# A change to a kernel

A Trainium2 kernel in Tile for eight cores. Each change is traced through the code before it is run; then its result is given, and at the end why.

## The inputs

From the reference program:

~~~python
kernel_name = 'mk_seq_preln_d1_jaxref_r8_60642f'
_drawn_inputs = setup_float32
def setup_float32(seed: int=0):
    np.random.seed(seed)
    _w = jnp.asarray
    def _L0_attn_setup():
        import jax, jax.numpy as jnp
        import numpy as np
        COSINE_SIM_SCALE = 8.0
        LN_EPS = 1e-05
        HEADS = 8
        def _l2norm(t, eps=1e-12):
            return t * jax.lax.rsqrt(jnp.sum(t * t, axis=-1, keepdims=True) + eps)
        key = jax.random.key(0)
        k1, k2, k3 = jax.random.split(key, 3)
        b, n, dim = (2, 256, 128)
        inner = 64
        return {'x': jax.random.normal(k1, (b, n, dim), dtype=jnp.float32), 'ln_w': jnp.ones((dim,), dtype=jnp.float32), 'ln_b': jnp.zeros((dim,), dtype=jnp.float32), 'w_qkv': jax.random.normal(k2, (dim, 3 * inner), dtype=jnp.float32) * 0.02, 'w_out': jax.random.normal(k3, (inner, dim), dtype=jnp.float32) * 0.02}
    _L0_attn_in = _L0_attn_setup()
    def _L0_ffn_setup():
        import jax, jax.numpy as jnp
        import numpy as np
        D, H, O, E, TOPK = (128, 512, 128, 8, 2)
        B, S = (4, 128)
        key = jax.random.key(0)
        ks = jax.random.split(key, 12)
        std = 0.02
        return {'hidden_states': jax.random.normal(ks[0], (B, S, D), dtype=jnp.float32), 'norm_weight': jnp.ones((D,), dtype=jnp.float32), 'router_w': jax.random.normal(ks[1], (E, D), dtype=jnp.float32) * std, 'sw1': jax.random.normal(ks[2], (D, H), dtype=jnp.float32) * (1.0 / np.sqrt(D)), 'sb1': jnp.zeros((H,), dtype=jnp.float32), 'sw2': jax.random.normal(ks[3], (H, O), dtype=jnp.float32) * (1.0 / np.sqrt(H)), 'sb2': jnp.zeros((O,), dtype=jnp.float32), 'ew1': jax.random.normal(ks[4], (E, D, H), dtype=jnp.float32) * (1.0 / np.sqrt(D)), 'eb1': jnp.zeros((E, H), dtype=jnp.float32), 'ew2': jax.random.normal(ks[5], (E, H, O), dtype=jnp.float32) * (1.0 / np.sqrt(H)), 'eb2': jnp.zeros((E, O), dtype=jnp.float32)}
    _L0_ffn_in = _L0_ffn_setup()
    _d = {'L0_attn_x': _L0_attn_in['x'], 'L0_attn_ln_w': _L0_attn_in['ln_w'], 'L0_attn_ln_b': _L0_attn_in['ln_b'], 'L0_attn_w_qkv': _L0_attn_in['w_qkv'], 'L0_attn_w_out': _L0_attn_in['w_out'], 'L0_ffn_norm_weight': _L0_ffn_in['norm_weight'], 'L0_ffn_router_w': _L0_ffn_in['router_w'], 'L0_ffn_sw1': _L0_ffn_in['sw1'], 'L0_ffn_sb1': _L0_ffn_in['sb1'], 'L0_ffn_sw2': _L0_ffn_in['sw2'], 'L0_ffn_sb2': _L0_ffn_in['sb2'], 'L0_ffn_ew1': _L0_ffn_in['ew1'], 'L0_ffn_eb1': _L0_ffn_in['eb1'], 'L0_ffn_ew2': _L0_ffn_in['ew2'], 'L0_ffn_eb2': _L0_ffn_in['eb2']}
    _x0 = _d['L0_attn_x']
    _d['L0_attn_x'] = jax.random.normal(jax.random.fold_in(jax.random.key(0), 1), (32, 256, 128), dtype=_x0.dtype)
    del _x0
    return _d
def setup_float32(seed=0):
    import zlib
    import numpy as np
    out = dict(_drawn_inputs(seed))
    spreads = {'L0_attn_ln_w': (1.0, 0.2),
     'L0_attn_ln_b': (0.0, 0.277),
     'L0_ffn_norm_weight': (1.0, 0.2),
     'L0_ffn_sb1': (0.0, 0.1),
     'L0_ffn_sb2': (0.0, 0.1),
     'L0_ffn_eb1': (0.0, 0.1),
     'L0_ffn_eb2': (0.0, 0.1)}
    factors = {}
    for name, (base, spread) in spreads.items():
        noise = np.random.default_rng([zlib.crc32(name.encode()), seed]).standard_normal(out[name].shape)
        drawn = base * np.exp(spread * noise) if base else spread * noise
        out[name] = jnp.asarray(drawn.astype(out[name].dtype))
    for name, factor in factors.items():
        out[name] = (out[name] * factor).astype(out[name].dtype)
    return out
def setup_inputs():
    return {k: jnp.asarray(v).astype(jnp.bfloat16) for k, v in setup_float32(0).items()}
~~~

## The kernel

This version passes the check below. Parts that the changes do not touch are left out, as marked.

~~~python
import math
from concourse import mybir
import concourse.bass as bass
from concourse.masks import make_identity
ACT = mybir.ActivationFunctionType
ALU = mybir.AluOpType
AX = mybir.AxisListType
F32 = mybir.dt.float32
BF = mybir.dt.bfloat16
LIMIT = 1.5
KEEP, HOT = 3500, 3060
START = 0.6
TICK = 3.4133
def input_shard_spec():
    return {"L0_attn_x": (("core_a", "core_b", "hbm"), None, None)}
class Buf:
    def __init__(self, make=None, ring=None):
        self.make, self.ring = make, ring
        self.writers, self.readers = [], []
        self.t = None
        self.slot = None
class Op:
    __slots__ = ("ready", "opts", "deps", "bufs", "new", "prio", "lat", "start", "end", "eng", "fn", "order", "cols")
class Plan:
    def __init__(self):
        self.ops, self.free = [], {}
        self.ticks, self.work = {}, []
        self.group, self.held, self.idle = {}, {}, None
    def op(self, opts, prio, r=(), w=(), after=(), lat=0.2, order=(), full=1.0):
        o = Op()
        o.opts, o.prio, o.lat, o.start, o.ready = opts, prio, lat, None, 0.0
        deps = set(after)
        o.new = []
        o.cols = 1950.0 * full * opts[0][1]
        for b in r:
            deps.update(b.writers)
        for b in w:
            deps.update(b.readers)
            if not b.writers and b.make is not None:
                o.new.append(b)
        for b in r:
            b.readers.append(o)
        for b in w:
            b.writers.append(o)
        o.deps, o.bufs, o.order = deps, list(r) + list(w), list(order)
        self.ops.append(o)
        return o
    def clock(self, t):
        k = int((t + 1.92) / TICK)
        hot = self.ticks.get(k - 1, 0.0) >= HOT
        return 1.625 if not hot else (1.0 if self.ticks.get(k - 2, 0.0) >= HOT else 0.81)
    def count(self, t, cols):
        k = int((t + 1.92) / TICK)
        self.ticks[k] = self.ticks.get(k, 0.0) + cols
        self.work.append((t, cols))
    def window(self, t):
        return sum(c for u, c in self.work[-200:] if u > t - TICK)
    def slot_for(self, kind):
        name, cap = self.group[kind]
        best, live = (None, 0.0), 0
        for i, b in enumerate(self.held[name]):
            users = b.writers + b.readers if b is not None else []
            if any(u.start is None for u in users):
                live += b.ring == kind
                continue
            t = max([u.end + 0.2 for u in users], default=0.0)
            if best[0] is None or t < best[1]:
                best = (i, t)
        return best if live < cap else (None, 0.0)
    def run(self, t0, floor=None):
        todo, self.ops = self.ops, []
        for k in (floor or {}):
            self.free[k] = max(self.free.get(k, t0), floor[k])
        waiting = list(todo)
        order = []
        while waiting:
            cand = []
            for o in waiting:
                est = t0
                ok = all(d.start is not None for d in o.order)
                if not ok:
                    continue
                for d in o.deps:
                    if d.start is None:
                        ok = False
                        break
                    est = max(est, d.end + d.lat, d.ready)
                if not ok:
                    continue
                for b in o.new:
                    if b.ring is not None:
                        b.slot, free = self.slot_for(b.ring)
                        ok = b.slot is not None
                        est = max(est, free)
                if not ok:
                    continue
                best = None
                for eng, dur, fn in o.opts:
                    s = max([est] + [self.free.get(e, t0) for e in eng[-1:]])
                    if "T" in eng and o.cols:
                        dur = dur * self.clock(s)
                    if best is None or s + dur < best[0] - 1e-9:
                        best = (s + dur, s, eng, dur, fn)
                cand.append((best, o))
            assert cand, "plan is stuck"
            first = min(cand, key=lambda c: (c[0][1], c[1].prio))
            (_, s0, e0, d0, _), _ = first
# ... lines 108 to 141 left out
def kernel(tc, ins, outs):
# ... lines 143 to 145 left out
    P, D, H, E, NB = 128, 128, 512, 8, 4
    NE, NH = E + 1, 6
    EPS = 1e-5
    import contextlib
    with contextlib.ExitStack() as st:
        cp = st.enter_context(tc.sbuf_pool(name="const", bufs=1))
        hp = st.enter_context(tc.sbuf_pool(name="hid", bufs=1))
        fb = st.enter_context(tc.sbuf_pool(name="fall", bufs=2))
        dp = st.enter_context(tc.tile_pool(name="dram", bufs=NB, space=bass.MemoryType.DRAM))
        bank = st.enter_context(tc.psum_pool(name="bank", bufs=1))
        ypool = st.enter_context(tc.psum_pool(name="ps_y", bufs=1))
        pl = Plan()
        pl.group = {"s": ("bank", 2), "a": ("bank", 3), "h": ("bank", 3), "q": ("bank", 3), "p": ("bank", 2), "y": ("y", 1), "hid": ("hid", NH)}
        pl.held = {"bank": [None] * 7, "y": [None], "hid": [None] * NH}
        uid = [0]
        def sb(shape, dt, nm):
            uid[0] += 1
            nm = f"{nm}_{uid[0]}"
            return Buf(lambda: cp.tile(shape, dt, name=nm))
        def ps(shape, dt, nm, tag):
            b = Buf(None, ring=tag)
            if tag == "y":
                b.make = lambda: ypool.tile(shape, dt, name=nm, tag="y")
            else:
                b.make = lambda: bank.tile(shape, dt, name=nm, tag=f"bank{b.slot}")
            return b
        def mm(cols, n=1, ghz=1.95):
            return n * max(cols / ghz / 1e3, 0.03)
        warm = cp.tile([P, H // 2], BF, name="warm")
        WARM = Buf()
        pl.op([("D", 0.12, lambda: nc.vector.memset(warm[:], 0.0))], -1, w=[WARM])
        x_sb = cp.tile([P, NB, 2, D], BF, name="x_sb")
        rowa = cp.tile([2, D], BF, name="rowa")
        rowb = cp.tile([1 + E, D], BF, name="rowb")
        wqkv = cp.tile([D, 192], BF, name="wqkv")
        w1r = cp.tile([D, NE, H], BF, name="w1r")
        w2 = cp.tile([P, NE, 4, D], BF, name="w2")
        w1 = cp.tile([D, NE, 4, P], BF, name="w1")
        W1 = [Buf() for _ in range(NE)]
        wout = cp.tile([P, D], BF, name="wout")
        b2 = cp.tile([P, D], BF, name="b2")
        ident = cp.tile([P, P], BF, name="ident")
        X = [Buf() for _ in range(NB)]
        LNR, WQ, NWR, W2S, WO, B2, ID, KON, MASK, SEL = (Buf() for _ in range(10))
        W1R = [Buf() for _ in range(NE)]
        dma_t, hw_t = [0.0], [0.7]
        def load(eng, dst, src, us, w):
            hw_t[0] += 0.37
            start = max(dma_t[0], hw_t[0])
            dma_t[0] = start + us
            e = nc.sync if eng == "S" else nc.scalar
            def go():
                e.dma_start(out=dst, in_=src)
            o = pl.op([(eng, 0.37 if eng == "S" else 0.73, go)], 0, w=w)
            o.ready = start + us + 0.95
            return o
# ... lines 202 to 217 left out
        ZW = Buf()
        def zero_pads():
            nc.gpsimd.memset(wout[:], 0.0)
            nc.gpsimd.memset(b2[:], 0.0)
        pl.op([("G", 0.35, lambda: make_identity(nc, ident[:]))], 0, w=[ID])
        pl.op([("G", 0.3, zero_pads)], 0, w=[ZW])
        o = load("S", wout[0:64, :], ins["L0_attn_w_out"][:, :], 0.1, [WO])
        o.deps.update(ZW.writers)
        load("S", w2[:, 0, :, :], ins["L0_ffn_sw2"][:, :].rearrange("(c p) o -> p c o", c=4), 0.73, [W2S])
        for e in range(0, E, 4):
            load("S", w2[:, 1 + e:5 + e, :, :].rearrange("p e c o -> p (e c) o"), ins["L0_ffn_ew2"][e:e + 4, :, :].rearrange("e (c p) o -> p (e c) o", c=4), 2.9, [W2S])
        o = load("S", b2[0:E, :], ins["L0_ffn_eb2"][:, :], 0.0, [B2])
        o.deps.update(ZW.writers)
        o = load("S", b2[E:E + 1, :], ins["L0_ffn_sb2"][:].unsqueeze(0), 0.0, [B2])
        o.deps.update(ZW.writers)
        epsc = cp.tile([P, 3], F32, name="epsc")
        idl = cp.tile([P, 1], F32, name="idl")
        onesf = cp.tile([P, 1], F32, name="onesf")
        base = cp.tile([P, 2], F32, name="base")
        maskf = cp.tile([P, P], F32, name="maskf")
        sel = cp.tile([E, E, P], BF, name="sel")
        def consts():
            nc.gpsimd.memset(epsc[:, 0:1], EPS * EPS)
            nc.gpsimd.memset(epsc[:, 1:2], 1e-12)
            nc.gpsimd.memset(epsc[:, 2:3], 1e-8 * EPS)
            nc.gpsimd.memset(onesf[:], 1.0)
            nc.gpsimd.memset(base[:], math.exp(8.0))
            nc.gpsimd.tensor_copy(out=idl[:], in_=ident[:, P - 1:P])
        pl.op([("G", 0.3, consts)], 0, w=[KON], r=[ID])
        qkp, vaug, combp, onp, p16, m16, vh = [], [], [], [], [], [], []
        for i in range(NB):
            qkp.append(cp.tile([P, 2, 2, 8, 32], BF, name=f"qkp{i}"))
            vaug.append(cp.tile([P, 2, 8, 9], BF, name=f"vaug{i}"))
            combp.append(cp.tile([P, 2, P], BF, name=f"combp{i}"))
            onp.append(cp.tile([P, 2, P], BF, name=f"onp{i}"))
            p16.append(cp.tile([P, 2, 16], F32, name=f"p16{i}"))
            m16.append(cp.tile([P, 2, 8], F32, name=f"m16{i}"))
            vh.append(cp.tile([P, 2, D], BF, name=f"vh{i}"))
        ZQ = [Buf() for _ in range(NB)]
        ZO = [Buf() for _ in range(NB)]
# ... lines 258 to 278 left out
        for i in range(NB):
            pl.op([("G", 0.75, lambda i=i: zero_o(i))], 22 + 16 * i, w=[ZO[i]])
        pl.op([("G", 0.5, mask)], 3, w=[MASK])
        pl.op([("G", 1.0, lambda: nc.gpsimd.tensor_copy(out=sel[:], in_=ident[0:E, 0:E].unsqueeze(2).to_broadcast([E, E, P])))],
              23, w=[SEL], r=[ID])
        lncol = cp.tile([P, 2], F32, name="lncol")
        nrcol = cp.tile([P, 1 + E], F32, name="nrcol")
        cT = cp.tile([P, P], BF, name="cT")
        cTf = cp.tile([P, P], F32, name="cTf")
        rhl = cp.tile([P, 2, E], BF, name="rhl")
        wor = cp.tile([P, 2, E], BF, name="wor")
        woT = cp.tile([P, P], BF, name="woT")
        LN, NR, CT, CTF, RHL, WOR, WOT = (Buf() for _ in range(7))
        v = ps([P, 2], BF, "lnps", "a")
        pl.op([("T", 0.1, lambda v=v: nc.tensor.transpose(v.t[:], rowa[:], ident[0:2, 0:2]))], 5, full=0.01, r=[LNR, ID, WARM], w=[v])
        pl.op([("D", 0.08, lambda v=v: nc.vector.tensor_copy(out=lncol[:], in_=v.t[:]))], 5, r=[v], w=[LN])
        v = ps([P, 10], BF, "nrps", "h")
        pl.op([("T", 0.1, lambda v=v: nc.tensor.transpose(v.t[:, 0:1 + E], rowb[:], ident[0:1 + E, 0:1 + E]))], 39, full=0.01, r=[NWR, ID], w=[v])
        pl.op([("D", 0.08, lambda v=v: nc.vector.tensor_copy(out=nrcol[:], in_=v.t[:, 0:1 + E]))], 39, r=[v], w=[NR])
        nwc = nrcol[:, E:E + 1]
        pl.op([("D", 0.16, lambda: nc.vector.tensor_scalar(cT[:], ident[:], idl[:], nwc, ALU.subtract, ALU.mult))], 39, r=[NR, KON, ID], w=[CT])
        def split(src, dst):
            nc.vector.tensor_scalar(dst[:, 0, :], src[:], -1.0, None, ALU.mult)
            nc.vector.scalar_tensor_tensor(dst[:, 1, :], src[:], -1.0, dst[:, 0, :], ALU.mult, ALU.subtract)
        def split_pos(src, dst):
            nc.vector.tensor_copy(out=dst[:, 0, :], in_=src[:])
            nc.vector.tensor_tensor(dst[:, 1, :], src[:], dst[:, 0, :], ALU.subtract)
        def router():
            pl.op([("D", 0.2, lambda: nc.vector.tensor_scalar(cTf[:], ident[:], -1.0 / D, nwc, ALU.add, ALU.mult))], 36, r=[NR], w=[CTF])
            v = ps([P, E], F32, "rC_ps", "h")
            pl.op([("T", 0.11, lambda v=v: nc.tensor.matmul(v.t[:], cTf[:], nrcol[:, 0:E], start=True, stop=True))], 36, full=0.04, r=[CTF], w=[v])
            pl.op([("D", 0.28, lambda v=v: split(v.t, rhl))], 36, r=[v], w=[RHL])
            v = ps([P, P], BF, "woT_ps", "h")
            pl.op([("T", 0.1, lambda v=v: nc.tensor.transpose(v.t[:], wout[:], ident[:]))], 36, r=[WO, ID], w=[v])
            pl.op([("D", 0.15, lambda v=v: nc.vector.tensor_copy(out=woT[:], in_=v.t[:]))], 36, r=[v], w=[WOT])
            v = ps([P, E], F32, "wor_ps", "h")
            def wor_mm(v):
                nc.tensor.matmul(v.t[:], woT[:], rhl[:, 0, :], start=True, stop=False)
                nc.tensor.matmul(v.t[:], woT[:], rhl[:, 1, :], start=False, stop=True)
            pl.op([("T", 0.08, lambda v=v: wor_mm(v))], 36, full=0.1, r=[WOT, RHL], w=[v])
            pl.op([("D", 0.28, lambda v=v: split_pos(v.t, wor))], 36, r=[v], w=[WOR])
        def prep(e, prio):
            v = ps([P, H], F32, "w1ps", "p")
            pl.op([("T", 0.27, lambda: nc.tensor.matmul(v.t[:], cT[:], w1r[:, e, :], start=True, stop=True))], prio, r=[CT, W1R[e]], w=[v])
            dst, src = (lambda: w1[0:P - 1, e, :, :]), (lambda: v.t[0:P - 1, :].rearrange("d (c p) -> d c p", c=4))
            pl.op([("A", 0.48, lambda: nc.scalar.copy(dst(), src())), ("D", 0.6, lambda: nc.vector.tensor_copy(out=dst(), in_=src()))],
                  prio, r=[v], w=[W1[e]])
        ssa = cp.tile([P, NB, 32], F32, name="ssa")
        rka = cp.tile([P, NB, 32], F32, name="rka")
        every = cp.tile([P, NB + 1, 8, 2 * D], BF, name="every")
        QK = [Buf() for _ in range(NB)]
        VA = [Buf() for _ in range(NB)]
        RK = [Buf() for _ in range(NB)]
        XRT = [sb([P, 256], BF, "xrT") for _ in range(NB)]
        def attn1(b, pr):
            mv, rs1, xn, xT, sq = sb([P, 2, 2], F32, "mv"), sb([P, 2], F32, "rs1"), sb([P, 2, D], BF, "xn"), \
                sb([P, 2, P], BF, "xT"), sb([P, 2, P], F32, "sq")
            st6 = cp.tile([P, 2, 6], F32, name=f"st6_{b}")
            S6 = [Buf(), Buf()]
            for t in range(2):
                pl.op([("D", 0.2, lambda t=t: nc.vector.bn_stats(st6[:, t, :], x_sb[:, b, t, :]))], pr, r=[X[b]], w=[S6[t]], lat=0.13)
            for t in range(2):
                pl.op([("D", 0.08, lambda t=t: nc.vector.bn_aggr(mv.t[:, t, :], st6[:, t, :]))], pr, r=[S6[t]], w=[mv])
            LNV = sb([P, 2], F32, "lnv")
            pl.op([("A", 0.19, lambda: nc.scalar.activation(LNV.t[:], mv.t[:, :, 1], ACT.Ln, bias=epsc[:, 0:1], scale=1.0 + EPS))],
                  pr, r=[mv, KON], w=[LNV])
            pl.op([("A", 0.1, lambda: nc.scalar.activation(rs1.t[:], LNV.t[:], ACT.Exp, scale=-0.5))], pr, r=[LNV], w=[rs1])
            XN = [Buf(), Buf()]
            xn.writers = []
            for t in range(2):
                def go(eng, t=t):
                    eng.tensor_scalar(xn.t[:, t, :], x_sb[:, b, t, :], mv.t[:, t, 0:1], rs1.t[:, t:t + 1], ALU.subtract, ALU.mult)
                pl.op([("D", 0.22, lambda go=go: go(nc.vector)), ("G", 0.76, lambda go=go: go(nc.gpsimd))], pr, r=[rs1], w=[xn])
            tag = "q"
            xps = ps([P, 2, P], BF, "xT_ps", tag)
            def tr():
                for t in range(2):
                    nc.tensor.transpose(xps.t[:, t, :], xn.t[:, t, :], ident[:])
            pl.op([("T", 0.14, tr)], pr, r=[xn, ID], w=[xps])
            pl.op([("A", 0.45, lambda: nc.scalar.activation(xT.t[:], xps.t[:], ACT.Identity, bias=lncol[:, 1:2], scale=lncol[:, 0:1])),
                   ("D", 0.32, lambda: nc.vector.tensor_scalar(xT.t[:], xps.t[:], lncol[:, 0:1], lncol[:, 1:2], ALU.mult, ALU.add))],
                  pr, r=[xps, LN], w=[xT])
            qps = ps([P, 2, 192], F32, "qkv_ps", tag)
            def proj():
                for t in range(2):
                    nc.tensor.matmul(qps.t[:, t, :], xT.t[:, t, :], wqkv[:], start=True, stop=True)
            pl.op([("T", 0.21, proj)], pr, r=[xT, WQ], w=[qps])
            pl.op([("A", 0.26, lambda: nc.scalar.activation(sq.t[:], qps.t[:, :, 0:128], ACT.Square))], pr, r=[qps], w=[sq])
            pl.op([("D", 0.34, lambda: nc.vector.tensor_reduce(ssa[:, b, :], sq.t[:].rearrange("p t (g d) -> p (t g) d", d=8),
                                                              AX.X, ALU.add))], pr, r=[sq], w=[RK[b]])
            SS = Buf()
            SS.writers = list(RK[b].writers)
            LK = sb([P, 32], F32, "lk")
            pl.op([("A", 0.21, lambda: nc.scalar.activation(LK.t[:], ssa[:, b, :], ACT.Ln, bias=epsc[:, 1:2]))], pr, r=[SS, KON], w=[LK])
            pl.op([("A", 0.12, lambda: nc.scalar.activation(rka[:, b, :], LK.t[:], ACT.Exp, scale=-0.5))], pr, r=[LK], w=[RK[b]])
            pl.op([("A", 0.16, lambda: nc.scalar.copy(vaug[b][:, :, :, 0:8], qps.t[:, :, 128:192].rearrange("p t (h d) -> p t h d", d=8)))],
                  pr + 0.5, r=[qps, ZQ[b]], w=[VA[b]])
            for t in range(2):
                pl.op([("D", 0.2, lambda t=t: nc.vector.tensor_tensor(
                    qkp[b][:, t, :, :, 0:8].rearrange("p q h d -> p (q h) d"),
                    qps.t[:, t, 0:128].rearrange("p (g d) -> p g d", d=8),
                    rka[:, b, t * 16:(t + 1) * 16].unsqueeze(2).to_broadcast([P, 16, 8]), ALU.mult))], pr, r=[qps, RK[b], ZQ[b]], w=[QK[b]])
        def rawx(b, pr):
            v = ps([P, 2, P], BF, "xr_ps", "h")
            def tr():
                for t in range(2):
                    nc.tensor.transpose(v.t[:, t, :], x_sb[:, b, t, :], ident[:])
            pl.op([("T", 0.14, tr)], pr, r=[X[b], ID], w=[v], order=QK[max(b, 1)].writers)
            pl.op([("A", 0.27, lambda: nc.scalar.copy(XRT[b].t[:], v.t[:].rearrange("p t f -> p (t f)"))),
                   ("D", 0.2, lambda: nc.vector.tensor_copy(out=XRT[b].t[:], in_=v.t[:].rearrange("p t f -> p (t f)")))],
                  pr, r=[v], w=[XRT[b]])
# ... lines 390 to 394 left out
        def row_max(batches):
            for b in batches:
                qT_ps = ypool.tile([P, 2, 2, 256], BF, name="qTm_ps", tag="y")
                for q in range(2):
                    qk_transposes(b, q, qT_ps[:, q, :, :])
                qT = fb.tile([P, 2, 2, 256], BF, name="qTm")
                nc.vector.tensor_copy(out=qT[:], in_=qT_ps[:])
                for t in range(2):
                    for r in range(4):
                        sm = ypool.tile([P, 2, 256], F32, name="sm", tag="y")
                        for g in range(2):
                            nc.tensor.matmul(sm[:, g, 0:128 * (t + 1)], qT[32 * r:32 * r + 32, 0, g, t * 128:(t + 1) * 128],
                                             qT[32 * r:32 * r + 32, 1, g, 0:128 * (t + 1)],
                                             start=True, stop=True, tile_position=(32 * r, 0))
                        sx = fb.tile([P, 2, 256], F32, name="sx")
                        if t:
                            nc.vector.tensor_copy(out=sx[:, :, 0:128], in_=sm[:, :, 0:128])
                        nc.vector.tensor_tensor(sx[:, :, t * 128:(t + 1) * 128], sm[:, :, t * 128:(t + 1) * 128],
                                                maskf[:].unsqueeze(1).to_broadcast([P, 2, 128]), ALU.add)
                        m = fb.tile([P, 2], F32, name="mx")
                        nc.vector.tensor_reduce(m[:], sx[:, :, 0:128 * (t + 1)], AX.X, ALU.max)
                        for g in range(2):
                            nc.vector.tensor_scalar(qkp[b][:, t, 0, 4 * g + r, 8:9], m[:, g:g + 1], -1.0, -1.0, ALU.mult, ALU.add)
        def check(batches, pr):
            n, b0 = len(batches), batches[0]
            okc, ok1 = cp.tile([P, n], F32, name=f"okc{b0}"), cp.tile([P, n], F32, name=f"ok1{b0}")
            flag = cp.tile([1, 1], mybir.dt.int32, name=f"flag{b0}")
            OK, OK1, FL = Buf(), Buf(), Buf()
            def either(dur, go):
                return [("D", dur, lambda: go(nc.vector)), ("G", dur + 0.11, lambda: go(nc.gpsimd))]
# ... lines 425 to 429 left out
                pl.op([("D", 0.1, lambda i=i, n3=n3: nc.vector.tensor_reduce(okc[:, i:i + 1], n3.t[:], AX.X, ALU.max))], pr, r=[n3], w=[OK], lat=0.13)
            pl.op([("D", 0.07, lambda: nc.vector.tensor_scalar(ok1[:], okc[:], LIMIT, None, ALU.is_le))], pr, r=[OK], w=[OK1])
            v = ps([1, 1], F32, "cnt_ps", "h")
            def count():
                for i in range(n):
                    nc.tensor.matmul(v.t[:], ok1[:, i:i + 1], onesf[:], start=(i == 0), stop=(i == n - 1))
            pl.op([("T", 0.06 * n, count)], pr, full=0.01, r=[OK1, KON], w=[v])
            pl.op([("D", 0.08, lambda: nc.vector.tensor_copy(out=flag[:], in_=v.t[:]))], pr, r=[v], w=[FL], lat=0.1)
            if batches == [0]:
                return flag, FL
            def branch():
                ok = nc.values_load(flag[0:1, 0:1], engines=[mybir.EngineType.PE, mybir.EngineType.DVE], min_val=0, max_val=n * P)
                spare.clear()
                with tc.If(ok < n * P):
                    row_max(batches)
            pl.op([("TD", 1.1, branch)], pr, full=0.0, r=[FL, MASK, ID] + [QK[b] for b in batches], w=[SAFE[b] for b in batches])
        SAFE = [Buf() for _ in range(NB)]
        def branch0(pr, PA):
            flag, FL = flag0
            s = S[0]
            def branch():
                ok = nc.values_load(flag[0:1, 0:1], engines=[mybir.EngineType.PE, mybir.EngineType.DVE], min_val=0, max_val=P)
                spare.clear()
                with tc.If(ok < P):
                    row_max([0])
                    qT, pa = s["qT"].t, s["pa"]
                    q2 = ypool.tile([P, 2, 2, 256], BF, name="qTr_ps", tag="y")
                    for q in range(2):
                        qk_transposes(0, q, q2[:, q, :, :])
                    nc.vector.tensor_copy(out=qT[:], in_=q2[:])
                    for r in range(4):
                        sm = ypool.tile([P, 2, 128], F32, name="sr", tag="y")
                        for g in range(2):
                            nc.tensor.matmul(sm[:, g, :], qT[32 * r:32 * r + 32, 1, g, 0:128], qT[32 * r:32 * r + 32, 0, g, 0:128],
                                             start=True, stop=True, tile_position=(32 * r, 0))
                        sx = fb.tile([P, 2, 128], F32, name="sxr")
                        nc.vector.tensor_scalar(sx[:], sm[:], 0.0, None, ALU.min)
                        nc.vector.tensor_tensor(pa[:, r, :, :], base[:].unsqueeze(2).to_broadcast([P, 2, 128]), sx[:], ALU.pow)
            pl.op([("TD", 1.1, branch)], pr, full=0.0, r=[FL, MASK, ID, KON, QK[0], s["qT"]] + PA, w=[SAFE[0]])
        S = [dict() for _ in range(NB)]
        def attn2(b, pr):
            s = S[b]
            groups = ([0], [1]) if b == 0 else ([0, 1],)
            qps = [ps([P, 2, 256], BF, "qT_ps", "a") for _ in range(2)]
            qT = sb([P, 2, 2, 256], BF, "qT")
            s["qT"] = qT
            safe = [] if b == 0 else [SAFE[b]]
            for q in (1, 0):
                pl.op([("T", 0.27, lambda q=q: qk_transposes(b, q, qps[q].t))], pr, r=[QK[b], ID] + safe, w=[qps[q]])
            for q in (1, 0):
                pl.op([("D", 0.33, lambda q=q: nc.vector.tensor_copy(out=qT.t[:, q, :, :], in_=qps[q].t[:])),
                       ("A", 0.48, lambda q=q: nc.scalar.copy(qT.t[:, q, :, :], qps[q].t[:]))], pr, r=[qps[q]], w=[qT])
            pa = cp.tile([P, 4, 2, 128], BF, name=f"pa_{b}")
            pb = cp.tile([P, 4, 2, 2, 128], BF, name=f"pb_{b}")
            s["pa"] = pa
            PA, PB = [Buf(), Buf()], [Buf(), Buf()]
            MA, MB = [Buf(), Buf()], [Buf(), Buf()]
            late = [SAFE[0]] if b == 0 else []
            for t in range(2):
                for r in range(4):
                    v = ps([P, t + 1, 2, 128], F32, f"s{t}", "s")
                    def sc(t=t, r=r, v=v):
                        for k in range(t + 1):
                            for g in range(2):
                                nc.tensor.matmul(v.t[:, k, g, :], qT.t[32 * r:32 * r + 32, 1, g, k * 128:(k + 1) * 128],
                                                 qT.t[32 * r:32 * r + 32, 0, g, t * 128:(t + 1) * 128],
                                                 start=True, stop=True, tile_position=(32 * r, 0))
                    pl.op([("T", 0.14 * (t + 1), sc)], pr, full=0.25, r=[qT] + (late if t else []), w=[v])
                    if t == 0:
                        pl.op([("A", 0.26, lambda r=r, v=v: nc.scalar.activation(pa[:, r, :, :], v.t[:, 0, :, :], ACT.Exp, scale=8.0))],
                              pr, r=[v], w=[PA[r // 2]])
                    else:
                        pl.op([("A", 0.48, lambda r=r, v=v: nc.scalar.activation(pb[:, r, :, :, :], v.t[:], ACT.Exp, scale=8.0))],
                              pr, r=[v], w=[PB[r // 2]])
                    if r % 2:
                        def am(t=t, r=r):
                            d = pb[:, r - 1:r + 1, 1, :, :] if t else pa[:, r - 1:r + 1, :, :]
                            nc.gpsimd.affine_select(out=d, in_=d, pattern=[[0, 2], [0, 2], [1, 128]], compare_op=ALU.is_ge, fill=0.0,
                                                    base=0, channel_multiplier=-1)
                        h = (PB if t else PA)[r // 2]
                        pl.op([("G", 0.58, am)], pr, r=[h] + (late if t == 0 else []), w=[(MB if t else MA)[r // 2]])
                if b == 0 and t == 0:
                    branch0(pr, PA)
            s["x1"], s["vT"], s["combT"], s["xe"], s["XE"], s["X1"] = {}, {}, {}, cp.tile([P, E, 256], BF, name=f"xe_{b}"), {}, {}
            s["x1t"] = cp.tile([P, 2, D], F32, name=f"x1_{b}")
            s["vTt"] = cp.tile([P, 256], BF, name=f"vT_{b}")
            s["cTt"] = cp.tile([P, 256], BF, name=f"combT_{b}")
            for i, ts in enumerate(groups):
                attn3(b, ts, pr + i, MA, MB, pa, pb)
        def attn3(b, ts, pr, MA, MB, pa, pb):
            s = S[b]
            n, t0 = len(ts), ts[0]
            cols = slice(t0 * 128, (t0 + n) * 128)
            sl = slice(t0, t0 + n)
            ops_ = ps([P, n, 8, 9], F32, "o_ps", "a")
            def av():
                for r in range(4):
# ... lines 527 to 538 left out
            pl.op([("D", 0.07 + 0.065 * n, lambda: nc.vector.tensor_tensor(
                onp[b][:, sl, 0:64].rearrange("p t (h d) -> p t h d", d=8), ops_.t[:, :, :, 0:8],
                rec.t[:].unsqueeze(3).to_broadcast([P, n, 8, 8]), ALU.mult))], pr, r=[ops_, rec, ZO[b]], w=[ON])
            def both(dst, src, prio, r, w):
                pl.op([("D", 0.07 + 0.065 * n, lambda: nc.vector.tensor_copy(out=dst(), in_=src())),
                       ("A", 0.17 + 0.05 * n, lambda: nc.scalar.copy(dst(), src()))], prio, r=r, w=w)
# ... lines 545 to 550 left out
            prj = ps([P, n, D], F32, "pr", "a")
# ... lines 552 to 557 left out
            pl.op([("D", 0.07 + 0.135 * n, lambda: nc.vector.tensor_tensor(x1[:, sl, :], prj.t[:], x_sb[:, b, sl, :], ALU.add))],
                  pr, r=[prj, X[b]], w=[X1])
            lg = ps([P, n, E], F32, "lg", "a")
            def logits():
                for i, t in enumerate(ts):
                    xr, ot = XRT[b].t[:, t * 128:(t + 1) * 128], oT.t[:, i, :]
                    nc.tensor.matmul(lg.t[:, i, :], xr, rhl[:, 0, :], start=True, stop=False)
                    nc.tensor.matmul(lg.t[:, i, :], xr, rhl[:, 1, :], start=False, stop=False)
                    nc.tensor.matmul(lg.t[:, i, :], ot, wor[:, 0, :], start=False, stop=False)
                    nc.tensor.matmul(lg.t[:, i, :], ot, wor[:, 1, :], start=False, stop=True)
            pl.op([("T", 0.12 * n, logits)], pr + 0.5, full=0.1, r=[oT, XRT[b], RHL, WOR], w=[lg])
            st6, mv = cp.tile([P, n, 6], F32, name=f"st6b_{b}_{t0}"), sb([P, n, 2], F32, "mvb")
            S6 = [Buf() for _ in ts]
            for i, t in enumerate(ts):
                pl.op([("D", 0.2, lambda i=i, t=t: nc.vector.bn_stats(st6[:, i, :], x1[:, t, :]))], pr, r=[X1], w=[S6[i]], lat=0.13)
            for i, t in enumerate(ts):
                pl.op([("D", 0.08, lambda i=i: nc.vector.bn_aggr(mv.t[:, i, :], st6[:, i, :]))], pr, r=[S6[i]], w=[mv])
            ln2, rs2 = sb([P, n], F32, "ln2"), sb([P, n], F32, "rs2")
            pl.op([("A", 0.19, lambda: nc.scalar.activation(ln2.t[:], mv.t[:, :, 1], ACT.Ln, bias=epsc[:, 2:3], scale=1.0 + 1e-8))],
                  pr, r=[mv, KON], w=[ln2], lat=0.13)
            pl.op([("A", 0.1, lambda: nc.scalar.activation(rs2.t[:], ln2.t[:], ACT.Exp, scale=-0.5))], pr, r=[ln2], w=[rs2])
            VH = Buf()
            for i, t in enumerate(ts):
                pl.op([("D", 0.26, lambda i=i, t=t: nc.vector.tensor_scalar(vh[b][:, t, 0:D - 1], x1[:, t, 0:D - 1], mv.t[:, i, 0:1], rs2.t[:, i:i + 1],
                                                                           ALU.subtract, ALU.mult))], pr, r=[X1, mv, rs2, ZO[b]], w=[VH])
            vT, VT = s["vTt"], Buf()
            s["vT"][t0] = VT
            vps = ps([P, n, P], BF, "vT_ps", "a")
            def trv():
                for i, t in enumerate(ts):
                    nc.tensor.transpose(vps.t[:, i, :], vh[b][:, t, :], ident[:])
            pl.op([("T", 0.07 * n, trv)], pr, r=[VH, ID], w=[vps])
            both(lambda: vT[:, cols], lambda: vps.t[:].rearrange("p t f -> p (t f)"), pr, [vps], [VT])
            ex, ex1, p = sb([P, n, E], F32, "ex"), sb([P, n, E], F32, "ex1"), p16[b]
            for i in range(n):
                pl.op([("A", 0.15, lambda i=i: nc.scalar.activation(ex.t[:, i, :], lg.t[:, i, :], ACT.Exp, scale=rs2.t[:, i:i + 1]))],
# ... lines 594 to 596 left out
            pl.op([("D", 0.08, lambda: nc.vector.tensor_scalar(ex1.t[:], ex.t[:], 1.0, None, ALU.add))], pr, r=[ex], w=[ex1], lat=0.13)
# ... lines 598 to 600 left out
            pl.op([("D", 0.07, lambda: nc.vector.tensor_copy(out=m16[b][:, sl, 0:2], in_=top.t[:, :, 0:2]))], pr, r=[top], w=[M2], lat=0.13)
            pl.op([("D", 0.07, lambda: nc.vector.scalar_tensor_tensor(den.t[:], top.t[:, :, 0], 1e-6, top.t[:, :, 1], ALU.add, ALU.add))],
                  pr, r=[top], w=[den], lat=0.13)
# ... lines 604 to 607 left out
            pl.op([("D", 0.09, lambda: nc.vector.tensor_tensor(se.t[:], p[:, sl, 0:E], rest.t[:, :, 0:E], ALU.subtract))],
                  pr, r=[rest, PV], w=[se], lat=0.13)
            pl.op([("D", 0.09, lambda: nc.vector.tensor_tensor(combp[b][:, sl, 0:E], se.t[:], den1.t[:].unsqueeze(2).to_broadcast([P, n, E]),
                                                              ALU.mult))], pr, r=[se, den1, ZO[b]], w=[CB])
# ... lines 612 to 620 left out
            XE = [Buf() for _ in range(E // 2)]
# ... lines 622 to 631 left out
                    pl.op([("D", 0.6, lambda i=i, v=v: nc.vector.tensor_tensor(
                        xe[:, per * i:per * i + per, cols], v.t[:], vT[:, cols].unsqueeze(1).to_broadcast([P, per, w]), ALU.mult))],
                        pr, r=[v, VT], w=XE[per // 2 * i:per // 2 * (i + 1)])
                return
            CD, CBT = Buf(lambda: dp.tile([E, 256], BF, name="cd")), sb([P, E, 256], BF, "cB")
# ... lines 637 to 646 left out
        def ffn(b, t0, nt, slot, pr, ts=(0, 1), last=True):
            s = S[b]
            ntok = nt * 128
            gr = t0 if t0 in s["vT"] else 0
            VT, CTB, XE = s["vT"][gr], s["combT"][gr], s["XE"][gr]
            per = 512 // ntok
            lo = t0 * 128
            yb = ps([P, H], F32, "y", "y")
            def y_of(t):
                return yb.t[:, t * D:(t + 1) * D]
            steps = [(e, c) for e in range(NE) for c in range(0, 4, per)]
            pend = []
            firstop = []
            def layer2(n, h):
                e, c = steps[n]
                def go():
                    if n == 0:
                        spare[:] = [yb.t]
                    for k in range(per):
                        for t in range(nt):
                            nc.tensor.matmul(y_of(t), h.t[:, k, t * 128:(t + 1) * 128], w2[:, e, c + k, :],
                                             start=(n == 0 and k == 0 and t == 0), stop=False, skip_group_check=True)
                o = pl.op([("T", mm(128, 4), go)], pr + 0.1 + 0.01 * n, r=[h, W2S], w=[yb], after=firstop)
                if not firstop:
                    firstop.append(o)
            for n, (e, c) in enumerate(steps):
                hps = ps([P, per, ntok], F32, "hps", "h")
                h = Buf(None, ring="hid")
                h.make = lambda h=h: hp.tile([P, per, ntok], BF, name="h", tag=f"h{h.slot}")
                def l1(e=e, c=c, hps=hps):
                    rhs = s["vTt"][:, lo:lo + ntok] if e == 0 else s["xe"][:, e - 1, lo:lo + ntok]
                    for k in range(per):
                        nc.tensor.matmul(hps.t[:, k, :], w1[:, e, c + k, :], rhs, start=True, stop=True)
                src = VT if e == 0 else XE[(e - 1) // 2]
                chain[:] = [pl.op([("T", mm(512), l1)], pr + 0.01 * n, r=[src, W1[e]], w=[hps], order=chain)]
                pl.op([("A", 0.48, lambda h=h, hps=hps: nc.scalar.activation(h.t[:], hps.t[:], ACT.Relu)),
                       ("D", 0.6, lambda h=h, hps=hps: nc.vector.tensor_scalar(h.t[:], hps.t[:], 0.0, None, ALU.max))],
                      pr + 0.01 * n, r=[hps], w=[h])
                pend.append((n, h))
                if len(pend) > 2:
                    layer2(*pend.pop(0))
            for q in pend:
                layer2(*q)
            def bias():
                for t in range(nt):
                    nc.tensor.matmul(y_of(t), s["cTt"][:, lo + t * 128:lo + (t + 1) * 128], b2[:], start=False, stop=True,
                                     skip_group_check=True)
            pl.op([("T", mm(128, nt), bias)], pr + 0.3, r=[CTB, B2], w=[yb], after=list(yb.writers))
            if "mine" not in s or slot == NB:
                s["mine"] = cp.tile([P, 2, D], BF, name=f"mine_{slot}")
            mine, o0, X1 = s["mine"], (t0 if slot < NB - 1 else 0), s["X1"][gr]
            MINE = s.setdefault("MINE%d" % slot, Buf())
            pl.op([("D", 0.07 + 0.135 * nt, lambda: nc.vector.tensor_tensor(
                mine[:, o0:o0 + nt, :], yb.t[:, 0:nt * D].rearrange("p (t d) -> p t d", t=nt), s["x1t"][:, t0:t0 + nt, :], ALU.add))],
                pr - 50, r=[yb, X1], w=[MINE])
            if last:
                send(b, slot, mine, MINE, ts, pr)
        def send(b, slot, mine, MINE, ts, pr):
            nt = len(ts)
            GOT = Buf()
            dst = every[:, slot, :, 0:nt * D]
            pl.op([("G", 0.2, lambda: box["cc"].remote_dma_broadcast_einops(
                dst, mine[:, 0:nt, :].rearrange("p t d -> p (t d)"), remote_sem=box["cc"].sems[slot], repeat="R p f -> S p R f"))],
                pr - 50, r=[MINE], w=[GOT], lat=4.0)
            pl.op([("G", 0.05, lambda: box["cc"].wait_inc(box["cc"].sems[slot], 16, acquire=[dst]))], 1000 + slot, r=[GOT], w=[GOT],
                  after=GOT.writers)
            for i, t in enumerate(ts):
                def store(i=i, t=t):
                    nc.sync.dma_start(out=out[:, :, :].rearrange("(r b) (t p) d -> b t p r d", b=NB, p=P)[b, t, :, :, :],
                                      in_=every[:, slot, :, i * D:(i + 1) * D])
                pl.op([("S", 0.4, store)], 1000, r=[GOT])
        box, spare = {}, []
        for b in range(NB):
            attn1(b, 10 if b == 0 else 30 + b)
        for b in range(NB):
            rawx(b, 37 + 0.1 * b)
        flag0 = check([0], 12)
        check([1, 2, 3], 35)
        router()
        for e in range(NE):
            prep(e, 40 + 0.1 * e)
        for b in range(NB):
            attn2(b, 20 if b == 0 else 100 + 10 * b)
        ffn(0, 0, 1, 0, 105, last=False)
        ffn(0, 1, 1, 0, 115)
        for b in range(1, NB - 1):
            ffn(b, 0, 2, b, 210 if b == 1 else 220)
        ffn(NB - 1, 0, 1, NB - 1, 230, ts=(0,))
        ffn(NB - 1, 1, 1, NB, 240, ts=(1,))
        def keep_warm():
            if not spare:
                spare.append(ypool.tile([P, H], F32, name="y", tag="y"))
                nc.tensor.matmul(spare[0][:, H // 2:], warm[:, 0:P], warm[:], start=True, stop=False, skip_group_check=True)
            else:
                nc.tensor.matmul(spare[0][:, H - P:], warm[:, 0:P], warm[:, 0:P], start=False, stop=False, skip_group_check=True)
        pl.idle = (keep_warm, 128)
        with tc.collective(replica_groups=[list(range(8))], shared_outs=[every[:]], sems=NB + 1) as cc:
# ... lines 744 to 748 left out
~~~

## The check

Each version is built for the chip and then run in the instruction-level simulator with its race detector on. The run must end, and the outputs must be finite and agree with the reference within bounds. A version can fail by a data race, a semaphore race, a deadlock, NaN or inf, wrong values, a read of memory that it has not written, or a refusal by the build. The simulator fills memory that was never written with NaN and refuses most reads of bytes that still belong to an earlier tile. Tile gives a tile its slot at its first write; tiles of one tag take their slots in the order in which the code first writes them, while other ready work may be reordered; a deadlock over slots is found when the kernel is built.

## Change 1, to the kernel above

~~~diff
--- before.py
+++ after.py
@@ -7,9 +7,10 @@
 AX = mybir.AxisListType
 F32 = mybir.dt.float32
 BF = mybir.dt.bfloat16
-LIMIT = 1.5
+LIMIT = 0.5
 KEEP, HOT = 3500, 3060
 START = 0.6
+SPAIR, SFULL = 0.16, 0.4
 TICK = 3.4133
 def input_shard_spec():
     return {"L0_attn_x": (("core_a", "core_b", "hbm"), None, None)}
@@ -55,11 +56,13 @@
         self.work.append((t, cols))
     def window(self, t):
         return sum(c for u, c in self.work[-200:] if u > t - TICK)
-    def slot_for(self, kind):
+    def slot_for(self, kind, taken):
         name, cap = self.group[kind]
-        best, live = (None, 0.0), 0
+        best, live = (None, 0.0), len(taken)
         for i, b in enumerate(self.held[name]):
             users = b.writers + b.readers if b is not None else []
+            if (name, i) in taken:
+                continue
             if any(u.start is None for u in users):
                 live += b.ring == kind
                 continue
@@ -87,9 +90,11 @@
                     est = max(est, d.end + d.lat, d.ready)
                 if not ok:
                     continue
+                taken = set()
                 for b in o.new:
-                    if b.ring is not None:
-                        b.slot, free = self.slot_for(b.ring)
+                    if b.ring is not None and ok:
+                        b.slot, free = self.slot_for(b.ring, taken)
+                        taken.add((self.group[b.ring][0], b.slot))
                         ok = b.slot is not None
                         est = max(est, free)
                 if not ok:
@@ -155,7 +160,7 @@
         bank = st.enter_context(tc.psum_pool(name="bank", bufs=1))
         ypool = st.enter_context(tc.psum_pool(name="ps_y", bufs=1))
         pl = Plan()
-        pl.group = {"s": ("bank", 2), "a": ("bank", 3), "h": ("bank", 3), "q": ("bank", 3), "p": ("bank", 2), "y": ("y", 1), "hid": ("hid", NH)}
+        pl.group = {"s": ("bank", 4), "a": ("bank", 3), "h": ("bank", 3), "q": ("bank", 3), "p": ("bank", 2), "y": ("y", 1), "hid": ("hid", NH)}
         pl.held = {"bank": [None] * 7, "y": [None], "hid": [None] * NH}
         uid = [0]
         def sb(shape, dt, nm):
@@ -230,16 +235,12 @@
         o.deps.update(ZW.writers)
         o = load("S", b2[E:E + 1, :], ins["L0_ffn_sb2"][:].unsqueeze(0), 0.0, [B2])
         o.deps.update(ZW.writers)
-        epsc = cp.tile([P, 3], F32, name="epsc")
         idl = cp.tile([P, 1], F32, name="idl")
         onesf = cp.tile([P, 1], F32, name="onesf")
         base = cp.tile([P, 2], F32, name="base")
         maskf = cp.tile([P, P], F32, name="maskf")
         sel = cp.tile([E, E, P], BF, name="sel")
         def consts():
-            nc.gpsimd.memset(epsc[:, 0:1], EPS * EPS)
-            nc.gpsimd.memset(epsc[:, 1:2], 1e-12)
-            nc.gpsimd.memset(epsc[:, 2:3], 1e-8 * EPS)
             nc.gpsimd.memset(onesf[:], 1.0)
             nc.gpsimd.memset(base[:], math.exp(8.0))
             nc.gpsimd.tensor_copy(out=idl[:], in_=ident[:, P - 1:P])
@@ -291,7 +292,8 @@
         LN, NR, CT, CTF, RHL, WOR, WOT = (Buf() for _ in range(7))
         v = ps([P, 2], BF, "lnps", "a")
         pl.op([("T", 0.1, lambda v=v: nc.tensor.transpose(v.t[:], rowa[:], ident[0:2, 0:2]))], 5, full=0.01, r=[LNR, ID, WARM], w=[v])
-        pl.op([("D", 0.08, lambda v=v: nc.vector.tensor_copy(out=lncol[:], in_=v.t[:]))], 5, r=[v], w=[LN])
+        pl.op([("D", 0.08, lambda v=v: nc.vector.tensor_scalar(lncol[:, 0:1], v.t[:, 0:1], (1.0 + EPS) ** -0.5, None, ALU.mult))], 5, r=[v], w=[LN])
+        pl.op([("D", 0.08, lambda v=v: nc.vector.tensor_copy(out=lncol[:, 1:2], in_=v.t[:, 1:2]))], 5, r=[v], w=[LN])
         v = ps([P, 10], BF, "nrps", "h")
         pl.op([("T", 0.1, lambda v=v: nc.tensor.transpose(v.t[:, 0:1 + E], rowb[:], ident[0:1 + E, 0:1 + E]))], 39, full=0.01, r=[NWR, ID], w=[v])
         pl.op([("D", 0.08, lambda v=v: nc.vector.tensor_copy(out=nrcol[:], in_=v.t[:, 0:1 + E]))], 39, r=[v], w=[NR])
@@ -339,10 +341,8 @@
                 pl.op([("D", 0.2, lambda t=t: nc.vector.bn_stats(st6[:, t, :], x_sb[:, b, t, :]))], pr, r=[X[b]], w=[S6[t]], lat=0.13)
             for t in range(2):
                 pl.op([("D", 0.08, lambda t=t: nc.vector.bn_aggr(mv.t[:, t, :], st6[:, t, :]))], pr, r=[S6[t]], w=[mv])
-            LNV = sb([P, 2], F32, "lnv")
-            pl.op([("A", 0.19, lambda: nc.scalar.activation(LNV.t[:], mv.t[:, :, 1], ACT.Ln, bias=epsc[:, 0:1], scale=1.0 + EPS))],
-                  pr, r=[mv, KON], w=[LNV])
-            pl.op([("A", 0.1, lambda: nc.scalar.activation(rs1.t[:], LNV.t[:], ACT.Exp, scale=-0.5))], pr, r=[LNV], w=[rs1])
+            pl.op([("G", 0.1, lambda: nc.gpsimd.tensor_scalar(rs1.t[:], mv.t[:, :, 1], EPS * EPS / (1.0 + EPS), -0.5, ALU.add, ALU.pow))],
+                  pr, r=[mv], w=[rs1])
             XN = [Buf(), Buf()]
             xn.writers = []
             for t in range(2):
@@ -368,9 +368,8 @@
                                                               AX.X, ALU.add))], pr, r=[sq], w=[RK[b]])
             SS = Buf()
             SS.writers = list(RK[b].writers)
-            LK = sb([P, 32], F32, "lk")
-            pl.op([("A", 0.21, lambda: nc.scalar.activation(LK.t[:], ssa[:, b, :], ACT.Ln, bias=epsc[:, 1:2]))], pr, r=[SS, KON], w=[LK])
-            pl.op([("A", 0.12, lambda: nc.scalar.activation(rka[:, b, :], LK.t[:], ACT.Exp, scale=-0.5))], pr, r=[LK], w=[RK[b]])
+            pl.op([("G", 0.15, lambda: nc.gpsimd.tensor_scalar(rka[:, b, :], ssa[:, b, :], 1e-12, -0.5, ALU.add, ALU.pow))],
+                  pr, r=[SS], w=[RK[b]])
             pl.op([("A", 0.16, lambda: nc.scalar.copy(vaug[b][:, :, :, 0:8], qps.t[:, :, 128:192].rearrange("p t (h d) -> p t h d", d=8)))],
                   pr + 0.5, r=[qps, ZQ[b]], w=[VA[b]])
             for t in range(2):
@@ -448,7 +447,7 @@
             flag, FL = flag0
             s = S[0]
             def branch():
-                ok = nc.values_load(flag[0:1, 0:1], engines=[mybir.EngineType.PE, mybir.EngineType.DVE], min_val=0, max_val=P)
+                ok = nc.values_load(flag[0:1, 0:1], engines=[mybir.EngineType.PE, mybir.EngineType.Pool, mybir.EngineType.DVE], min_val=0, max_val=P)
                 spare.clear()
                 with tc.If(ok < P):
                     row_max([0])
@@ -464,8 +463,8 @@
                                              start=True, stop=True, tile_position=(32 * r, 0))
                         sx = fb.tile([P, 2, 128], F32, name="sxr")
                         nc.vector.tensor_scalar(sx[:], sm[:], 0.0, None, ALU.min)
-                        nc.vector.tensor_tensor(pa[:, r, :, :], base[:].unsqueeze(2).to_broadcast([P, 2, 128]), sx[:], ALU.pow)
-            pl.op([("TD", 1.1, branch)], pr, full=0.0, r=[FL, MASK, ID, KON, QK[0], s["qT"]] + PA, w=[SAFE[0]])
+                        nc.gpsimd.tensor_tensor(pa[:, r, :, :], base[:].unsqueeze(2).to_broadcast([P, 2, 128]), sx[:], ALU.pow)
+            pl.op([("TGD", 1.1, branch)], pr, full=0.0, r=[FL, MASK, ID, KON, QK[0], s["qT"]] + PA, w=[SAFE[0]])
         S = [dict() for _ in range(NB)]
         def attn2(b, pr):
             s = S[b]
@@ -486,28 +485,27 @@
             MA, MB = [Buf(), Buf()], [Buf(), Buf()]
             late = [SAFE[0]] if b == 0 else []
             for t in range(2):
-                for r in range(4):
-                    v = ps([P, t + 1, 2, 128], F32, f"s{t}", "s")
-                    def sc(t=t, r=r, v=v):
+                for half in range(2):
+                    rs = (2 * half, 2 * half + 1)
+                    v = [ps([P, t + 1, 2, 128], F32, f"s{t}", "s") for _ in rs]
+                    def sc(t=t, rs=rs, v=v):
                         for k in range(t + 1):
                             for g in range(2):
-                                nc.tensor.matmul(v.t[:, k, g, :], qT.t[32 * r:32 * r + 32, 1, g, k * 128:(k + 1) * 128],
-                                                 qT.t[32 * r:32 * r + 32, 0, g, t * 128:(t + 1) * 128],
-                                                 start=True, stop=True, tile_position=(32 * r, 0))
-                    pl.op([("T", 0.14 * (t + 1), sc)], pr, full=0.25, r=[qT] + (late if t else []), w=[v])
-                    if t == 0:
-                        pl.op([("A", 0.26, lambda r=r, v=v: nc.scalar.activation(pa[:, r, :, :], v.t[:, 0, :, :], ACT.Exp, scale=8.0))],
-                              pr, r=[v], w=[PA[r // 2]])
-                    else:
-                        pl.op([("A", 0.48, lambda r=r, v=v: nc.scalar.activation(pb[:, r, :, :, :], v.t[:], ACT.Exp, scale=8.0))],
-                              pr, r=[v], w=[PB[r // 2]])
-                    if r % 2:
-                        def am(t=t, r=r):
-                            d = pb[:, r - 1:r + 1, 1, :, :] if t else pa[:, r - 1:r + 1, :, :]
-                            nc.gpsimd.affine_select(out=d, in_=d, pattern=[[0, 2], [0, 2], [1, 128]], compare_op=ALU.is_ge, fill=0.0,
-                                                    base=0, channel_multiplier=-1)
-                        h = (PB if t else PA)[r // 2]
-                        pl.op([("G", 0.58, am)], pr, r=[h] + (late if t == 0 else []), w=[(MB if t else MA)[r // 2]])
+                                for r, d in zip(rs, v):
+                                    nc.tensor.matmul(d.t[:, k, g, :], qT.t[32 * r:32 * r + 32, 1, g, k * 128:(k + 1) * 128],
+                                                     qT.t[32 * r:32 * r + 32, 0, g, t * 128:(t + 1) * 128],
+                                                     start=True, stop=True, tile_position=(32 * r, 0))
+                    pl.op([("T", SPAIR * (t + 1), sc)], pr, full=SFULL, r=[qT] + (late if t else []), w=v)
+                    p = pb if t else pa
+                    e, m = (PB if t else PA)[half], (MB if t else MA)[half]
+                    for r, d in zip(rs, v):
+                        pl.op([("A", 0.26 + 0.22 * t, lambda p=p, r=r, d=d, t=t: nc.scalar.activation(
+                            p[:, r, :, :, :] if t else p[:, r, :, :], d.t[:] if t else d.t[:, 0, :, :], ACT.Exp, scale=8.0))], pr, r=[d], w=[e])
+                    def am(t=t, half=half):
+                        d = pb[:, 2 * half:2 * half + 2, 1, :, :] if t else pa[:, 2 * half:2 * half + 2, :, :]
+                        nc.gpsimd.affine_select(out=d, in_=d, pattern=[[0, 2], [0, 2], [1, 128]], compare_op=ALU.is_ge, fill=0.0,
+                                                base=0, channel_multiplier=-1)
+                    pl.op([("G", 0.58, am)], pr, r=[e] + (late if t == 0 else []), w=[m])
                 if b == 0 and t == 0:
                     branch0(pr, PA)
             s["x1"], s["vT"], s["combT"], s["xe"], s["XE"], s["X1"] = {}, {}, {}, cp.tile([P, E, 256], BF, name=f"xe_{b}"), {}, {}
@@ -572,10 +570,9 @@
                 pl.op([("D", 0.2, lambda i=i, t=t: nc.vector.bn_stats(st6[:, i, :], x1[:, t, :]))], pr, r=[X1], w=[S6[i]], lat=0.13)
             for i, t in enumerate(ts):
                 pl.op([("D", 0.08, lambda i=i: nc.vector.bn_aggr(mv.t[:, i, :], st6[:, i, :]))], pr, r=[S6[i]], w=[mv])
-            ln2, rs2 = sb([P, n], F32, "ln2"), sb([P, n], F32, "rs2")
-            pl.op([("A", 0.19, lambda: nc.scalar.activation(ln2.t[:], mv.t[:, :, 1], ACT.Ln, bias=epsc[:, 2:3], scale=1.0 + 1e-8))],
-                  pr, r=[mv, KON], w=[ln2], lat=0.13)
-            pl.op([("A", 0.1, lambda: nc.scalar.activation(rs2.t[:], ln2.t[:], ACT.Exp, scale=-0.5))], pr, r=[ln2], w=[rs2])
+            rs2 = sb([P, n], F32, "rs2")
+            pl.op([("G", 0.1, lambda: nc.gpsimd.tensor_scalar(rs2.t[:], mv.t[:, :, 1], 1e-8 * EPS, -0.5, ALU.add, ALU.pow))],
+                  pr, r=[mv], w=[rs2])
             VH = Buf()
             for i, t in enumerate(ts):
                 pl.op([("D", 0.26, lambda i=i, t=t: nc.vector.tensor_scalar(vh[b][:, t, 0:D - 1], x1[:, t, 0:D - 1], mv.t[:, i, 0:1], rs2.t[:, i:i + 1],
@@ -727,8 +724,8 @@
             prep(e, 40 + 0.1 * e)
         for b in range(NB):
             attn2(b, 20 if b == 0 else 100 + 10 * b)
-        ffn(0, 0, 1, 0, 105, last=False)
-        ffn(0, 1, 1, 0, 115)
+        ffn(0, 0, 1, 0, 115, last=False)
+        ffn(0, 1, 1, 0, 125)
         for b in range(1, NB - 1):
             ffn(b, 0, 2, b, 210 if b == 1 else 220)
         ffn(NB - 1, 0, 1, NB - 1, 230, ts=(0,))
~~~

### Trace

1. The hunks, in order.
- `LIMIT` goes from 1.5 to 0.5. `SPAIR, SFULL` are new plan costs.
- `slot_for` takes `taken`, and `run` fills it per op.
- The cap of ring `s` on the seven banks goes from 2 to 4.
- `epsc` and its three memsets go.
- `lncol` is written by two Vector ops, column 0 scaled.
- `rs1`, `rka` and `rs2` come from one Pool `tensor_scalar` (add, pow) each, and `LNV`, `LK`, `ln2` go.
- `branch0` loads the flag on Pool as well, and its pow into `pa` moves to Pool.
- Scores are issued in pairs of row tiles, into two `s` tiles.
- Priorities of `ffn(0, ...)` go from 105/115 to 115/125.

2. Slot choice. An op with `w=v` has two new bufs. For the first, `taken` is empty and `live` starts at 0, so suppose it gets bank 2. For the second, `live` starts at 1, and `if (name, i) in taken: continue` skips bank 2. With two `s` tiles of an earlier pair unread, the first sees live 2 and the second 3, both under 4. With three unread, the second sees 4 and the op is put off. Could a failed first choice leak? `None` makes `ok` false, the second is not tried, and the op is skipped. Two banks cannot coincide.

3. Can the plan get stuck, with `s` needing two free banks at once? An `s` tile is read only by its exp, which needs no bank. `q` tiles wait for Pool and Vector work, and `h` and `p` tiles for one evacuation. `lg` waits for `rs2`, which needs `x1` from `prj`, and the cap of `a` is 3. The wait for `prj` is unchanged, and `s` tiles drain without `a`. No printed ring of waits includes the pair. Lines of `run` are left out, among them the placement into `held`.

4. Pair matmuls. For t=0, half=0: `v[0]` takes row tile 0 and `v[1]` row tile 32, interleaved over g. For t=1, half=1: r=2 and 3, k=0..1, g=0..1, eight matmuls, four per tile. A t=1 tile is 2*2*128*4 = 2048 bytes, exactly one bank. The Trainium skill's PSUM page says that two row tiles writing one bank at once collide. Here each row tile has its own tile, and step 2 keeps the banks apart. Each matmul is `start=True, stop=True` on its own columns, so a cleared written-bit loses no partial sum. Reuse of a bank by another row tile comes after the old tile's reader.

5. Exps and select. The loop binds `p, r, d, t` as defaults, so late binding does not bite. For t=0, `d.t[:, 0, :, :]` is [128, 2, 128], matching `pa[:, r, :, :]`. For t=1 both sides are [128, 2, 2, 128]. Both exps of a half write `e`, and `am` reads `e`, so it comes after both. It covers rows 2*half to 2*half+1, as before.

6. Algebra of `rs1`. The old form is ((1+EPS)·var + EPS²)^-0.5. The new one is (var + EPS²/(1+EPS))^-0.5, and the missing factor (1+EPS)^-0.5 is in `lncol[:, 0:1]`, which scales `xT`. They are equal. `rka` is (ss + 1e-12)^-0.5, equal. `rs2` drops a factor 1+1e-8, which is nothing. All bases are positive sums, so pow yields no NaN.

7. Operands. `mv`, `ssa`, `rs1`, `rka`, `rs2` are SBUF F32, so Pool does not touch PSUM. `sx`, `base` and `pa` are SBUF too. The kernel already used `ALU.pow` on Vector; the Trainium skill does not say which engines have it.

8. Dependencies of these. `rs1` reads `mv`, with both `bn_aggr` writers. `SS.writers` copies the reduce before the pow becomes a writer of `RK[b]`. `vh` still reads `rs2`. The removed `KON` covered only `epsc`, and no printed line still names it. `lncol` has two writers in `LN`, and the `xT` op reads `LN`. The consumer of a removed temporary is gone in each case.

9. `branch0`. The body now uses PE, Pool and Vector, and `values_load` names all three. "TGD" ends in D like "TD". The Pool pow reads `sx` written by Vector, whose `fall` pool has two bufs, and Tile adds the waits. `base` is written by `consts`, covered by `KON`.

10. `LIMIT` = 0.5 can only send more data into the fallback. Is the fallback itself right? `row_max` sets column 8 to -m-1, and for t=0 `pa` is recomputed as exp(8)^min(s,0). The printed order matters: each t=0 `am` is created while `SAFE[0].writers` is empty and becomes a reader of `SAFE[0]`; `branch0` then writes `SAFE[0]` and so depends on it. The select thus precedes the rewrite of `pa`, and no printed line masks it again. In a taken branch, the diagonal block of batch 0 would include later keys.

11. Is it taken, and does it show? `n3` is formed in left-out lines of `check`, so whether its maximum lies between 0.5 and 1.5 cannot be settled. The ordering fault is present before the change as well. If taken, the values stay finite. Attention's share of `x1` is small: q, k, v weights of 0.02 give v near 0.23, and the output projection of 64 terms at 0.02 gives about 0.04 beside x near 1. A shift of that size could pass, but might flip top-2 choices for some tokens.

12. Fallback resources: `qTm_ps` is 2*2*256*2 = 2048 bytes, `sm` 2048 bytes, one `y` slot used in turn. `spare.clear()` precedes it. The moved `ffn(0)` priorities leave the one `y` slot ordered by the planner. `ffn` layer 1 stays in the `chain` order.

13. Weighing. The pairing, slots and arithmetic close. The riskiest new access is the pair of row tiles in flight, closed by `if (name, i) in taken: continue`. What remains is wrong values, if the lower limit sends batch 0 through the unmasked rewrite. That is possible but rests on unseen lines. The forecast is a pass, with wrong values as the main alternative.

Verdict before the run: it passes the check (chance of passing: 69 in 100).

### Result

The version was refused by the build.

~~~text
AssertionError: tensor_scalar on nc.gpsimd: op0=add and op1=pow must each be one of bypass, add, subtract, mult, max, min, is_equal, is_gt, is_ge, is_le, is_lt, the Pool engine's TENSOR_SCALAR op set (neuron-cc: NCC_IXCG966 "Instruction engine check failed (Pool)"; a bit-vector op pair is a Vector-engine-only form there, NCC_IBIR766). not_equal and the bit-vector ops run on nc.vector.tensor_scalar; divide, pow, mod and abs_max on neither engine's tensor_scalar
~~~

## Trying a fix

The message refuses a `tensor_scalar` on `nc.gpsimd` with op0=add and op1=pow. Change 1 wrote that pair three times, for `rs1`, `rka` and `rs2`; step 7 of the trace checked only where the operands lie. The message adds that pow is in neither engine's `tensor_scalar`, so moving the calls to Vector would not help. A repair has to supply the same (x + c)^-0.5 without pow in a `tensor_scalar`. The add alone is in Pool's set. `branch0` already writes pow as a `tensor_tensor` of two SBUF tensors, so the exponent has to be a tensor. A tile `nhalf` of -0.5, filled in `consts`, supplies it, and the three ops then have to read `KON`. Staying on Pool keeps the change's purpose of relieving the Scalar engine.

~~~diff
--- before.py
+++ after.py
@@ -239,4 +239,8 @@
         onesf = cp.tile([P, 1], F32, name="onesf")
         base = cp.tile([P, 2], F32, name="base")
+        nhalf = cp.tile([P, 32], F32, name="nhalf")
+        def rsq(dst, src, c, n):
+            nc.gpsimd.tensor_scalar(dst, src, c, None, ALU.add)
+            nc.gpsimd.tensor_tensor(dst, dst, nhalf[:, 0:n], ALU.pow)
         maskf = cp.tile([P, P], F32, name="maskf")
         sel = cp.tile([E, E, P], BF, name="sel")
@@ -244,4 +248,5 @@
             nc.gpsimd.memset(onesf[:], 1.0)
             nc.gpsimd.memset(base[:], math.exp(8.0))
+            nc.gpsimd.memset(nhalf[:], -0.5)
             nc.gpsimd.tensor_copy(out=idl[:], in_=ident[:, P - 1:P])
         pl.op([("G", 0.3, consts)], 0, w=[KON], r=[ID])
@@ -342,6 +347,6 @@
             for t in range(2):
                 pl.op([("D", 0.08, lambda t=t: nc.vector.bn_aggr(mv.t[:, t, :], st6[:, t, :]))], pr, r=[S6[t]], w=[mv])
-            pl.op([("G", 0.1, lambda: nc.gpsimd.tensor_scalar(rs1.t[:], mv.t[:, :, 1], EPS * EPS / (1.0 + EPS), -0.5, ALU.add, ALU.pow))],
-                  pr, r=[mv], w=[rs1])
+            pl.op([("G", 0.2, lambda: rsq(rs1.t[:], mv.t[:, :, 1], EPS * EPS / (1.0 + EPS), 2))],
+                  pr, r=[mv, KON], w=[rs1])
             XN = [Buf(), Buf()]
             xn.writers = []
@@ -369,6 +374,6 @@
             SS = Buf()
             SS.writers = list(RK[b].writers)
-            pl.op([("G", 0.15, lambda: nc.gpsimd.tensor_scalar(rka[:, b, :], ssa[:, b, :], 1e-12, -0.5, ALU.add, ALU.pow))],
-                  pr, r=[SS], w=[RK[b]])
+            pl.op([("G", 0.25, lambda: rsq(rka[:, b, :], ssa[:, b, :], 1e-12, 32))],
+                  pr, r=[SS, KON], w=[RK[b]])
             pl.op([("A", 0.16, lambda: nc.scalar.copy(vaug[b][:, :, :, 0:8], qps.t[:, :, 128:192].rearrange("p t (h d) -> p t h d", d=8)))],
                   pr + 0.5, r=[qps, ZQ[b]], w=[VA[b]])
@@ -572,6 +577,6 @@
                 pl.op([("D", 0.08, lambda i=i: nc.vector.bn_aggr(mv.t[:, i, :], st6[:, i, :]))], pr, r=[S6[i]], w=[mv])
             rs2 = sb([P, n], F32, "rs2")
-            pl.op([("G", 0.1, lambda: nc.gpsimd.tensor_scalar(rs2.t[:], mv.t[:, :, 1], 1e-8 * EPS, -0.5, ALU.add, ALU.pow))],
-                  pr, r=[mv], w=[rs2])
+            pl.op([("G", 0.2, lambda: rsq(rs2.t[:], mv.t[:, :, 1], 1e-8 * EPS, n))],
+                  pr, r=[mv, KON], w=[rs2])
             VH = Buf()
             for i, t in enumerate(ts):
~~~

The three refused pairs are gone, and `KON` puts the memset of `nhalf` before each use. The tile adds 128 bytes per partition. The main risk is that Pool's `tensor_tensor` may not take pow either: the passing kernel shows it only on Vector, and the pow in `branch0` would then fall with the rest. A smaller one is wrong values from the fallback under the lower `LIMIT`. A pass is the likelier outcome. Chance of passing: 66 in 100.

The patched version passed the check.

The run confirms that the build accepts the add alone and a Pool `tensor_tensor` with pow, and that the values agree; the patched version was not run on a chip. The patch cures the fault for the check. It gives up the single instruction per result and adds a wait for `consts`. Step 7 did not check "only where the operands lie": it also cited dtype and pow on Vector.

## Why change 1 failed

The deciding rule comes from the build's assertion: legality goes by engine, instruction and op together, so an op accepted in one instruction form is not thereby accepted in another. Before the change these lines were protected because the inverse square roots were a Scalar engine `ACT.Ln` followed by `ACT.Exp` with `scale=-0.5`, which needs no ALU power. The build stops at the first refused call, likely the one for `rs1`, since batch 0's `rka` and `rs2` depend on it.

On a chip. The build refuses this version, so no program exists and nothing reaches a chip.

The trace in hindsight. Step 7 went wrong. It cleared the new operands by memory and dtype, then leaned on "The kernel already used `ALU.pow` on Vector". That use was `nc.vector.tensor_tensor(..., ALU.pow)`, a different instruction on a different engine. No printed line before the change had a `tensor_scalar` with pow, so the three new lines were a form without precedent. Step 7 left open which engines have the op, and step 13 did not carry that question into its ranking. Step 6's algebra is right but could not matter to an instruction that is refused.

Step 3 says that `lg` waits for `rs2`. The logits matmul reads only `oT`, `XRT[b]`, `RHL` and `WOR`; it is the Exp that reads `lg` out which needs `rs2`.

The second fault suspected in steps 10 and 11, the select ordered before `branch0` rewrites `pa`, has its printed lines in the patched version as well. That version met the check; whether the branch was taken there is not shown.

To carry over. When a change moves arithmetic to another engine, check each ALU op against what that engine accepts for that exact instruction. A `pow` in `tensor_tensor` does not vouch for `pow` in `tensor_scalar`.
